# A change to a kernel

A Trainium2 kernel in raw Bass. Each change is traced through the code before it is run; then its result is given, and at the end why.

## The inputs

From the reference program:

~~~python
kernel_name = 'mk_recurrent_d4_jaxref_r8_51d1ce'
~~~

The reference program's inputs, by name, type and shape:

~~~text
L0_attn_x: float32 [16, 256, 128]
L0_attn_mask: bool [256, 256]
L0_attn_Wq: float32 [128, 128]
L0_attn_Wk: float32 [128, 128]
L0_attn_Wv: float32 [128, 128]
L0_attn_Wout: float32 [128, 128]
L0_ffn_Win: float32 [128, 64]
L0_ffn_bin_: float32 [64]
L0_ffn_W1: float32 [64, 16]
L0_ffn_b1: float32 [64, 16]
L0_ffn_W2: float32 [64, 16]
L0_ffn_b2: float32 [64]
L0_ffn_Wout: float32 [64, 128]
L0_ffn_bout: float32 [128]
L1_attn_W_q: float32 [128, 128]
L1_attn_b_q: float32 [128]
L1_attn_W_k: float32 [128, 128]
L1_attn_b_k: float32 [128]
L1_attn_W_v: float32 [128, 128]
L1_attn_b_v: float32 [128]
L1_attn_W_o: float32 [128, 128]
L1_attn_b_o: float32 [128]
L1_ffn_Ws: float32 [8, 128]
L1_ffn_bs: float32 [8]
L1_ffn_W1: float32 [8, 128, 128]
L1_ffn_b1: float32 [8, 128]
L1_ffn_W2: float32 [8, 128, 128]
L1_ffn_b2: float32 [8, 128]
L2_attn_ln_g: float32 [128]
L2_attn_ln_b: float32 [128]
L2_attn_W_in: float32 [128, 512]
L2_attn_conv_w: float32 [256, 1, 4]
L2_attn_conv_b: float32 [256]
L2_attn_W_xp: float32 [256, 40]
L2_attn_W_dt: float32 [8, 256]
L2_attn_dt_bias: float32 [256]
L2_attn_A_log: float32 [256, 16]
L2_attn_D_skip: float32 [256]
L2_attn_W_out: float32 [256, 128]
L2_ffn_Wr: float32 [128, 16]
L2_ffn_br: float32 [16]
L2_ffn_W1: float32 [16, 128, 512]
L2_ffn_b1: float32 [16, 512]
L2_ffn_W2: float32 [16, 512, 128]
L2_ffn_b2: float32 [16, 128]
L3_attn_Wq: float32 [128, 128]
L3_attn_bq: float32 [128]
L3_attn_Wk: float32 [128, 128]
L3_attn_bk: float32 [128]
L3_attn_Wv: float32 [128, 128]
L3_attn_bv: float32 [128]
L3_attn_Wg: float32 [128, 1]
L3_attn_bg: float32 [1]
L3_ffn_wqkv: float32 [2, 128, 1536]
L3_ffn_q_scale: float32 [2, 64]
L3_ffn_k_scale: float32 [2, 64]
L3_ffn_wo: float32 [2, 512, 128]
L3_ffn_ln_g: float32 [2, 128]
L3_ffn_ln_b: float32 [2, 128]
L3_ffn_w1: float32 [2, 128, 682]
L3_ffn_b1: float32 [2, 682]
L3_ffn_w2: float32 [2, 341, 128]
L3_ffn_b2: float32 [2, 128]
~~~

## The kernel

This version passes the check below. Parts that the changes do not touch are left out, as marked.

~~~python
import concourse.bass as bass
from concourse import mybir
from contextlib import ExitStack
from collections import namedtuple
import numpy as np
F32 = mybir.dt.float32
BF16 = mybir.dt.bfloat16
ALU = mybir.AluOpType
ACT = mybir.ActivationFunctionType
AX = mybir.AxisListType
D = 128
SEQ = 256
NB = 2
# ... lines 14 to 16 left out
NA, NR = 2, 4
# ... lines 18 to 44 left out
CONSTS = [("ident", 128), ("mean", 128), ("centre", 128), ("ones", 128), ("before", 128), ("sumsel", 128), ("bd8", 128), ("bd32", 128),
          ("unpad", NA * 128), ("kmask", 2), ("kadd", 4), ("decrow", SEQ), ("dectok", 2), ("rank8", E1), ("rank16", E2),
          ("dist", 2 * SEQ), ("qcos", SEQ), ("qsin", SEQ), ("kcos", SEQ), ("ksin", SEQ),
# ... lines 48 to 61 left out
class Link:
    def __init__(self, eng, sem):
        self.eng, self.sem, self.n = eng, sem, 0
    def __call__(self, ins):
        self.n += 1
        ins.then_inc(self.sem, 1)
        self.eng.wait_ge(self.sem, self.n)
        return ins
# ... lines 70 to 86 left out
LN_SEMS = "ln_centred ln_square ln_var ln_rstd xn_ready "
GATE_SEMS = "gate_log gate_arg gate_sigmoid "
LINKS = "act_link dve_link pool_link "
# ... lines 90 to 100 left out
def ln_scalar(nc, act, s, c, PB, link, n=0):
# ... lines 102 to 108 left out
def ln_vector(nc, dve, s, c, dst, PB, link, n=0):
# ... lines 110 to 113 left out
        link(nc.vector.scalar_tensor_tensor(out=u, in0=PB[:, 2 + h, 0:T // 2], scalar=c.eps, in1=u, op0=ALU.add, op1=ALU.mult))
        link(nc.vector.scalar_tensor_tensor(out=u, in0=u, scalar=-3.0, in1=r, op0=ALU.add, op1=ALU.mult))
        last = nc.vector.scalar_tensor_tensor(out=dst[:, half], in0=PB[:, h, 0:T // 2], scalar=-0.5, in1=u, op0=ALU.mult, op1=ALU.mult)
# ... lines 117 to 119 left out
    link(nc.vector.scalar_tensor_tensor(out=tmp, in0=tmp, scalar=-2.0, in1=recip, op0=ALU.add, op1=ALU.mult))
# ... lines 121 to 126 left out
def gate_exp(nc, act, s, c, n=0):
# ... lines 128 to 130 left out
def gate_scalar(nc, act, s, c, link, n=0):
    gate_log(nc, s, c, link)
    gate_exp(nc, act, s, c, n)
def gate_times(nc, c, link):
    link(nc.vector.tensor_tensor(c.lnc[:], c.S[:], c.Y[:], ALU.mult))
def gate_vector(nc, dve, s, c, link, n=0):
    gate_times(nc, c, link)
    gate_finish(nc, dve, s, c, link, n)
def gate_finish(nc, dve, s, c, link, n=0):
# ... lines 140 to 147 left out
ATT_SEMS = ("scores_ready max_taken turned qm_ready st_ready exp_done weighed_dve weighed_pool q_ready k_ready v_ready q_copied "
            "k0_copied k1_copied v_copied ctx_ready ctx_copied den_ready den_logged recip_ready z_ready att_ready att_done ")
BATCHES = NA * NB * 2
STBANKS = 3
PSLOTS = 3 * NR
SHIFT = 30.0
def batch(n):
    return n // (2 * NB), n // 2 % NB, n % 2
def att_buffers(nc, ctx, tag, **more):
    return buffers(nc, ctx, tag, QP=[NA, T], KP=[NA, 2, T], QM=[2, SEQ], PT=[PSLOTS, 2, SEQ], OS=[NA, T], LG=[T], RG=[NA, T],
# ... lines 158 to 162 left out
        if a == 0:
            for t in range(TT):
                last = nc.tensor.matmul(PB[:, 4, t * 128:(t + 1) * 128], c.XN[:, t * 128:(t + 1) * 128], w.v,
                                        start=True, stop=True)
            last.then_inc(s.v_ready, 1)
def att_tensor(nc, pe, s, c, w, b, PB, w_out, masked, beside=None):
    VT, MXP = c.VT, c.MXP
    def scores(n):
        a, sq, i = batch(n)
        if n == 0:
            pe.wait_ge(s.q_copied, 1)
            pe.wait_ge(s.k0_copied, 2)
        if n:
            pe.wait_ge(s.max_taken, 2 * n)
        for qt in range(2):
            q0 = sq * SEQ + qt * 128
            for r in range(NR):
                rows = slice(32 * r, 32 * r + 32)
                last = nc.tensor.matmul(PB[:, r, qt * SEQ:(qt + 1) * SEQ], b.QP[rows, a, q0:q0 + 128],
                                        b.KP[rows, a, i, sq * SEQ:(sq + 1) * SEQ], start=True, stop=True)
        last.then_inc(s.scores_ready, 1)
    def turn_max(n):
        pe.wait_ge(s.max_taken, 2 * n + 2)
        if n >= 3:
            pe.wait_ge(s.ctx_copied, (n - 1) // 2)
        for qt in range(2):
            last = nc.tensor.transpose(PB[:, 7, SEQ + qt * 128:SEQ + qt * 128 + 128], MXP[:, n % 2, qt, :], c.ident)
        last.then_inc(s.turned, 1)
    def scores_turned(n, pair):
        a, sq, i = batch(n)
        first = NR * n + 2 * pair
        if pair == 0:
            pe.wait_ge(s.qm_ready, n + 1)
        if n == 0 and pair == 0:
            pe.wait_ge(s.v_copied, 1)
            pe.wait_ge(s.q_copied, 2)
            pe.wait_ge(s.k1_copied, 2)
        if first >= 2:
            pe.wait_ge(s.exp_done, first - 1)
        for kt in range(2):
            k0 = sq * SEQ + kt * 128
            for u in (first, first + 1):
                rows = slice(32 * (u % NR), 32 * (u % NR) + 32)
                last = nc.tensor.matmul(PB[:, 4 + u % STBANKS, kt * SEQ:(kt + 1) * SEQ], b.KP[rows, a, i, k0:k0 + 128],
                                        b.QM[rows, n % 2, :], start=True, stop=True)
        last.then_inc(s.st_ready, 2)
# ... lines 209 to 216 stand in the diff
            for kt in range(2):
                for r in range(NR):
                    last = nc.tensor.matmul(PB[32 * r:32 * r + 32, 7, 0:SEQ], VT[:, 2 * sq + kt, 8 * a + 2 * r + i, :],
                                            b.PT[:, (NR * (2 * j + i) + r) % PSLOTS, kt, :], start=i == 0 and kt == 0,
                                            stop=i == 1 and kt == 1, tile_position=(0, 32 * r))
        last.then_inc(s.ctx_ready, 1)
    def totals(a):
        pe.wait_ge(s.ctx_copied, 2 * (a + 1))
        nc.tensor.matmul(PB[:, a, :], c.sumsel, b.OS[:, a, :], start=True, stop=True).then_inc(s.den_ready, 1)
    scores(0)
    for n in range(BATCHES):
        turn_max(n)
        if n + 1 < BATCHES:
            scores(n + 1)
        else:
            totals(0)
            if beside:
                beside(0)
        scores_turned(n, 0)
        if n and n % 2 == 0:
            values(n // 2 - 1)
        scores_turned(n, 1)
    values(BATCHES // 2 - 1)
    if beside:
        beside(1)
    totals(1)
    if beside:
        beside(2)
    for a in range(NA):
        pe.wait_ge(s.z_ready, a + 1)
        if a == 0:
            pe.wait_ge(s.exp_done, NR * BATCHES)
        last = nc.tensor.matmul(PB[:, 4, :], w_out[:, a * 128:(a + 1) * 128], b.Z[:, a, :], start=a == 0, stop=a == NA - 1)
    last.then_inc(s.att_ready, 1)
def copy_query(nc, act, s, b, PB, a, bias):
    act.wait_ge(s.q_ready, a + 1)
    nc.scalar.activation(b.QP[:, a, :], PB[:, 5 * a, :], ACT.Identity, scale=float(DH) ** -0.5,
                         bias=0.0 if bias is None else bias[:, a:a + 1]).then_inc(s.q_copied, 1)
def copy_keys_scalar(nc, act, s, c, b, PB, kadd):
    act.wait_ge(s.k_ready, 2)
    for i in range(2):
        nc.scalar.activation(b.KP[:, 1, i, :], PB[:, 6, :], ACT.Identity, scale=c.kmask[:, i:i + 1],
                             bias=kadd[:, 2 + i:3 + i]).then_inc(s.k1_copied, 1)
def copy_keys_vector(nc, dve, s, c, b, PB, kadd):
    dve.wait_ge(s.k_ready, 1)
    for i in range(2):
        nc.vector.tensor_scalar(b.KP[:, 0, i, :], PB[:, 1, :], c.kmask[:, i:i + 1], kadd[:, i:i + 1],
                                ALU.mult, ALU.add).then_inc(s.k0_copied, 1)
def copy_values(nc, dve, s, c, w, PB, masked):
    dve.wait_ge(s.v_ready, 1)
    for i in range(2):
        dst = c.VT[:, :, i::2, DH * i:DH * i + DH]
        src = PB[:, 4, :].rearrange("p (t h i d) -> p i t h d", t=TT, i=2, d=DH)[:, i]
        if masked:
            bias = w.bv.rearrange("p (h i d) -> p i h d", i=2, d=DH)[:, i].unsqueeze(1).broadcast_to([128, TT, NH // 2, DH])
# ... lines 272 to 275 left out
def att_scalar(nc, act, s, c, b, PB, link, beside=None):
    def exps(u):
        act.wait_ge(s.st_ready, u + 1)
        if u >= PSLOTS:
            act.wait_ge(s.ctx_ready, (u - PSLOTS) // (2 * NR) + 1)
        nc.scalar.activation(b.PT[:, u % PSLOTS].rearrange("p k q -> p (k q)"), PB[:, 4 + u % STBANKS, :],
                             ACT.Exp).then_inc(s.exp_done, 1)
    def copy_context(j):
        act.wait_ge(s.ctx_ready, j + 1)
        nc.scalar.activation(b.OS[:, j // NB, j % NB * SEQ:(j % NB + 1) * SEQ], PB[:, 7, 0:SEQ], ACT.Copy).then_inc(s.ctx_copied, 1)
    def invert(a):
        act.wait_ge(s.den_ready, a + 1)
        nc.scalar.activation(b.LG[:], PB[:, a, :], ACT.Ln).then_inc(s.den_logged, 1)
        act.wait_ge(s.den_logged, a + 1)
        nc.scalar.activation(b.RG[:, a, :], b.LG[:], ACT.Exp, scale=-1.0).then_inc(s.recip_ready, 1)
        act.wait_ge(s.recip_ready, a + 1)
    for n in range(BATCHES):
        exps(NR * n)
        exps(NR * n + 1)
        if n and n % 2 == 0:
            copy_context(n // 2 - 1)
        exps(NR * n + 2)
        exps(NR * n + 3)
    invert(0)
    if beside:
        beside(0)
    copy_context(BATCHES // 2 - 1)
    if beside:
        beside(1)
    invert(1)
    if beside:
        beside(2)
def att_vector(nc, dve, s, c, b, PB, link, masked, before=None, beside=None):
    def take_max(n):
        dve.wait_ge(s.scores_ready, n + 1)
        dst = c.MXP[:, n % 2].rearrange("p t (r c) -> p r t c", c=32)
        for pair in range(2):
            nc.vector.tensor_reduce(dst[:, 2 * pair:2 * pair + 2, :, 16 + n % 2],
                                    PB[:, 2 * pair:2 * pair + 2, :].rearrange("p r (t k) -> p r t k", k=SEQ),
                                    AX.X, ALU.max).then_inc(s.max_taken, 1)
    def add_max(n):
        a, sq, i = batch(n)
        dve.wait_ge(s.turned, n + 1)
        if n == 0 or n == 4:
            dve.wait_ge(s.q_copied, a + 1)
        if n >= 2:
            dve.wait_ge(s.st_ready, NR * (n - 1))
# ... lines 323 to 345 stand in the diff
        beside()
    for a in range(NA):
        dve.wait_ge(s.recip_ready, a + 1)
        divide(nc, b.Z[:, a, :], b.OS[:, a, :], PB[:, a, :], b.RG[:, a, :], b.DT[:], link).then_inc(s.z_ready, 1)
        dve.wait_ge(s.z_ready, a + 1)
L0_SEMS = LN_SEMS + ATT_SEMS + GATE_SEMS + LINKS + "in_ready hid_scalar hid_vector ffn_ready y_ready xT_ready x_ready "
def layer0(nc, c, w, PB):
    with ExitStack() as ctx:
        s = semaphores(nc, ctx, L0_SEMS)
        b = att_buffers(nc, ctx, "l0", H=[8, T])
        with nc.Block() as block:
            @block.tensor
            def _(pe):
                for t in range(TT):
                    last = nc.tensor.transpose(PB[:, 2, t * 128:(t + 1) * 128], c.XI0[:, t, :], c.ident)
                last.then_inc(s.xT_ready, 1)
                pe.wait_ge(s.x_ready, 1)
                ln_tensor(nc, pe, s, c, c.X[:], PB)
                keep_warm(nc, c, PB)
                def ffn(part):
                    if part == 0:
                        nc.tensor.matmul(PB[:, 2, :], w.win, c.XN[:], start=True, stop=True).then_inc(s.in_ready, 1)
                    elif part == 1:
                        for n, i in enumerate((1, 3, 5, 7)):
                            pe.wait_ge(s.hid_vector, n + 1)
                            nc.tensor.matmul(PB[:, 3, :], w.w2[:, i * 128:(i + 1) * 128], b.H[:, i, :],
                                             start=n == 0, stop=False).then_inc(s.ffn_ready, 1)
                    else:
                        for n, i in enumerate((0, 2, 4, 6)):
                            pe.wait_ge(s.hid_scalar, n + 1)
                            nc.tensor.matmul(PB[:, 3, :], w.w2[:, i * 128:(i + 1) * 128], b.H[:, i, :],
                                             start=False, stop=n == 3).then_inc(s.ffn_ready, 1)
                pe.wait_ge(s.xn_ready, 1)
                att_project(nc, pe, s, c, w, PB)
                att_tensor(nc, pe, s, c, w, b, PB, w.out, False, ffn)
            @block.scalar
            def _(act):
                link = Link(act, s.act_link)
                act.preload_act_table_set(EXP_LN)
                ln_scalar(nc, act, s, c, PB, link)
                def hidden_layer(part):
                    for i in ((0, 2), (4, 6), ())[part]:
                        act.wait_ge(s.hid_vector, 4)
                        nc.scalar.activation(b.H[:, i, :], PB[:, 2, :], ACT.Relu, scale=w.w1c[:, i:i + 1],
                                             bias=w.b1c[:, i:i + 1]).then_inc(s.hid_scalar, 1)
                for a in range(NA):
                    copy_query(nc, act, s, b, PB, a, None)
# ... lines 393 to 397 left out
            def _(dve):
                link = Link(dve, s.dve_link)
# ... lines 400 to 419 left out
L1_SEMS = (LN_SEMS + LINKS + "q_ready qf_relu qf_ready kv_ready kv_biased kf_ready kvsum_ready "
           "kvsum_masked num_ready den_ready recip_ready ctx_scaled att_ready att_done ones_set "
           "logits_ready logits_shifted route_exp pmax_ready route_ready pmaxT_ready routeT_ready xp_ready "
           "routeT_copied keep_ready hid_ready hid_done ffn_ready y_ready count_ready count_taken yT_ready saved next_loaded ")
def layer1(nc, c, w, r, it, x, x_mid, s_mid, PB):
    with ExitStack() as ctx:
        s = semaphores(nc, ctx, L1_SEMS)
        b = buffers(nc, ctx, "l1", QF=[T], KV=[TT, 257], KM=[NB, 128], KS=[NB, 128], RG=[T], LG=[T], CT=[T], DN=[T],
                    LO=[TT, E1], EX=[TT, E1], OH=[TT, E1], WK=[TT, E1], M1=[TT], SM=[TT], PX=[TT, 128],
                    XP=[T], OT=[T], PEN=[T, BF16], H=[2, T])
        with nc.Block() as block:
            @block.tensor
            def _(pe):
# ... lines 433 to 445 left out
                for sq in range(NB):
                    for t in range(2):
                        last = nc.tensor.matmul(PB[:, 4 + sq, 0:129], b.KV[:, 2 * sq + t, 0:128], b.KV[:, 2 * sq + t, 128:257],
# ... lines 449 to 459 left out
                for t in range(TT):
                    o = PB[:, 1, t * E1:(t + 1) * E1]
                    nc.tensor.matmul(o, c.before, b.OH[:, t, :], start=True, stop=t == 0)
# ... lines 463 to 469 left out
                for sq in range(NB):
                    last = nc.tensor.matmul(PB[:, 6, sq * SEQ:(sq + 1) * SEQ], b.KM[:, sq, :], b.QF[:, sq * SEQ:(sq + 1) * SEQ],
                                            start=True, stop=True)
                last.then_inc(s.num_ready, 1)
                for sq in range(NB):
                    last = nc.tensor.matmul(PB[:, 7, sq * SEQ:(sq + 1) * SEQ], b.KS[:, sq, :], b.QF[:, sq * SEQ:(sq + 1) * SEQ],
# ... lines 476 to 479 left out
                for e in range(E1 + 1):
# ... lines 481 to 484 left out
                    if e < E1:
# ... lines 486 to 488 left out
                        nc.tensor.matmul(PB[:, 4 + e % 2, :], c.identb[0:E1, e:e + 1].broadcast_to([E1, 128]), b.PEN[0:E1, :],
# ... lines 490 to 498 left out
                last.then_inc(s.yT_ready, 1)
            @block.scalar
            def _(act):
                link = Link(act, s.act_link)
# ... lines 503 to 519 left out
            def _(dve):
                link = Link(dve, s.dve_link)
                ln_vector(nc, dve, s, c, c.XN[:], PB, link).then_inc(s.xn_ready, 1)
                dve.wait_ge(s.logits_ready, 1)
                link(nc.vector.tensor_tensor(b.LO[:], PB[:, 0, 0:TT * E1].rearrange("p (t e) -> p t e", e=E1),
                                             w.bs.unsqueeze(1).broadcast_to([128, TT, E1]), ALU.add))
                link(nc.vector.tensor_reduce(b.M1[:], b.LO[:], AX.X, ALU.max))
                nc.vector.tensor_tensor(b.LO[:], b.LO[:], b.M1[:].unsqueeze(2).broadcast_to([128, TT, E1]),
# ... lines 528 to 530 left out
                link(nc.vector.tensor_tensor(b.WK[:], b.OH[:], c.rank8.unsqueeze(1).broadcast_to([128, TT, E1]), ALU.mult))
                link(nc.vector.tensor_reduce(b.M1[:], b.WK[:], AX.X, ALU.max))
                nc.vector.tensor_tensor(b.OH[:], b.WK[:], b.M1[:].unsqueeze(2).broadcast_to([128, TT, E1]),
# ... lines 534 to 536 left out
                link(nc.vector.tensor_tensor(b.KV[:, :, 0:256], PB[:, 2:4, :].rearrange("p a (t k) -> p (a t) k", k=256),
                                             w.bkv.unsqueeze(1).broadcast_to([128, TT, 256]), ALU.add))
# ... lines 539 to 545 left out
                nc.vector.tensor_copy(b.PX[:], b.SM[:].unsqueeze(2).broadcast_to([128, TT, 128])).then_inc(s.pmax_ready, 1)
                dve.wait_ge(s.kvsum_ready, 1)
                for sq in range(NB):
                    nc.vector.tensor_tensor(b.KM[:, sq, :], PB[:, 4 + sq, 0:128], c.bd8, ALU.mult)
                    last = nc.vector.tensor_scalar(b.KS[:, sq, :], c.bd8, PB[:, 4 + sq, 128:129], None, ALU.mult)
# ... lines 551 to 554 left out
                nc.vector.tensor_scalar(b.PEN[0:E1, :], b.OT[0:E1, :], -1.0, BIG, ALU.add, ALU.mult).then_inc(s.keep_ready, 1)
                dve.wait_ge(s.count_ready, 1)
                link(nc.vector.tensor_tensor(b.WK[:], PB[:, 1, 0:TT * E1].rearrange("p (t e) -> p t e", e=E1),
                                             r.base[:].unsqueeze(1).broadcast_to([128, TT, E1]), ALU.add))
# ... lines 559 to 570 left out
                dve.wait_ge(s.yT_ready, 1)
                nc.vector.tensor_copy(r.y[:, bass.ts(it, TT), :], PB[:, 0, :].rearrange("p (t d) -> p t d", d=D))
            @block.sync
            def _(sp):
                sp.dma_start(c.XI0[:], x[bass.ts(it + 1, T), :].rearrange("(t p) d -> p t d", p=128)).then_inc(s.next_loaded, 16)
# ... lines 576 to 579 left out
                sp.wait_ge(s.next_loaded, 16)
            @block.gpsimd
            def _(pool):
                nc.gpsimd.memset(b.KV[:, :, 256:257].rearrange("p t o -> p (t o)"), 1.0).then_inc(s.ones_set, 1)
                pool.wait_ge(s.qf_relu, 1)
                nc.gpsimd.tensor_tensor(b.QF[:].rearrange("p (s n) -> p s n", n=SEQ), b.QF[:].rearrange("p (s n) -> p s n", n=SEQ),
                                        c.decrow.unsqueeze(1).broadcast_to([128, NB, SEQ]), ALU.mult).then_inc(s.qf_ready, 1)
        clear(nc, s)
def place_tokens(nc, c, r, soft, tiles, x_mid, s_mid, y_mid):
    with ExitStack() as ctx:
# ... lines 590 to 593 left out
        with nc.Block() as block:
            @block.vector
            def _(dve):
                link = Link(dve, s.dve_link)
# ... lines 598 to 600 left out
                link(nc.vector.tensor_tensor(r.route[:], r.route[:], off[:].unsqueeze(1).broadcast_to([128, tiles, E1]), ALU.mult))
# ... lines 602 to 616 left out
ROUTE_SEMS = (LN_SEMS + GATE_SEMS + LINKS + "loaded0 loaded1 saved0 saved1 y_turned y_taken x_gated logits_ready logits_shifted route_exp "
              "route_ready count_ready count_taken idx_ready rows_turned rows_copied "
              "zero_set tails_ready padded ")
def layer2_route(nc, c, w, r, soft, x_mid, s_mid, y_mid, xn_mid, xs_mid, PB):
    with ExitStack() as ctx:
# ... lines 622 to 629 left out
        spread = lambda x, k: x.unsqueeze(2).broadcast_to([128, TT, k])
        def of(i):
            return c._replace(X=b.X[:, i % 2, :], S=b.SI[:, i % 2, :], XN=b.XN[:, i % 2, :])
        with nc.Block() as block:
            @block.sync
            def _(sp):
# ... lines 636 to 642 left out
                sp.dma_start(xs_mid[E2 * REGION:, :].rearrange("(t p) d -> p t d", p=128),
                             b.ZR[:].unsqueeze(1).broadcast_to([128, SPARE, 128])).then_inc(s.padded, 16)
                for i in range(CHUNKS):
                    sp.wait_ge(s.x_gated, i + 1)
# ... lines 647 to 662 left out
            def _(pe):
                def turn(i):
                    pe.wait_ge(loaded[i % 2], 48 * (i // 2 + 1))
                    if i:
                        pe.wait_ge(s.y_taken, i)
# ... lines 668 to 682 left out
                def counts(k):
# ... lines 684 to 687 left out
                    nc.tensor.matmul(PB[:, 6, 0:TT * E2], c.before, each, start=True, stop=True)
                    nc.tensor.matmul(PB[:, 6, TT * E2:2 * TT * E2], c.ones, each, start=True, stop=True).then_inc(s.count_ready, 1)
                for i in range(CHUNKS + 1):
# ... lines 691 to 695 left out
                    if i < CHUNKS:
                        pe.wait_ge(s.x_gated, i + 1)
                        ln_tensor(nc, pe, s, c, of(i).X, PB[:, 1:5], i)
            @block.scalar
            def _(act):
                link = Link(act, s.act_link)
                act.preload_act_table_set(EXP_LN)
                for i in range(CHUNKS + 1):
                    if i < CHUNKS:
                        act.wait_ge(s.y_taken, i + 1)
# ... lines 706 to 714 left out
                    if i < CHUNKS:
                        gate_exp(nc, act, s, c, i)
                        ln_scalar(nc, act, s, c, PB[:, 1:5], link, i)
            @block.vector
            def _(dve):
                link = Link(dve, s.dve_link)
                rank = c.rank16.unsqueeze(1).broadcast_to([128, TT, E2])
                def select(k):
# ... lines 723 to 725 left out
                    link(nc.vector.tensor_tensor(b.LO[:], PB[:, 5, 0:TT * E2].rearrange("p (t e) -> p t e", e=E2),
                                                 w.br.unsqueeze(1).broadcast_to([128, TT, E2]), ALU.add))
# ... lines 728 to 743 left out
                def place(k):
# ... lines 745 to 763 left out
                    link(nc.vector.tensor_tensor(r.gate[:, :, tiles], r.gate[:, :, tiles],
                                                 b.SM[:].unsqueeze(1).broadcast_to([128, 2, TT]), ALU.mult))
                nc.vector.memset(r.gate[:, :, TT * CHUNKS:], 0.0)
                link(nc.vector.tensor_copy(r.base[:, 0, :], c.expert))
                for i in range(CHUNKS + 1):
                    if i < CHUNKS:
                        dve.wait_ge(s.y_turned, i + 1)
                        nc.vector.tensor_copy(c.Y[:], PB[:, 0, :]).then_inc(s.y_taken, 1)
                        dve.wait_ge(s.y_taken, i + 1)
# ... lines 773 to 775 left out
                    if i < CHUNKS:
                        gate_finish(nc, dve, s, of(i), link, i)
                        dve.sem_inc(s.x_gated, 1)
# ... lines 779 to 786 left out
                full = c.full.unsqueeze(1).broadcast_to([128, E2, TOKENS // 128])
                tile = c.tile.unsqueeze(2).broadcast_to([128, TILES, E2])
                ends = b.EN[:].unsqueeze(1).broadcast_to([128, TILES, E2])
                link(nc.vector.tensor_tensor(b.CT[:], r.base[:, TT, :], c.expert, ALU.subtract))
                link(nc.vector.tensor_tensor(b.NF[:], b.CT[:].unsqueeze(2).broadcast_to([128, E2, TOKENS // 128]), full, ALU.is_gt))
# ... lines 792 to 806 left out
                link(nc.vector.tensor_tensor(b.PG[:], b.FP[:].unsqueeze(2).broadcast_to([128, pairs, E2]),
                                             c.expert.unsqueeze(1).broadcast_to([128, pairs, E2]), ALU.is_ge))
                link(nc.vector.tensor_tensor(b.PG[:], b.PG[:], b.SD[:].unsqueeze(1).broadcast_to([128, pairs, E2]), ALU.mult))
# ... lines 810 to 827 left out
MIX_SEMS = (LN_SEMS + LINKS + "xn_loaded0 xn_loaded1 xn_loaded2 s_stored rows_loaded0 rows_loaded1 first_loaded0 first_loaded1 second_loaded0 second_loaded1 tile_stored0 tile_stored1 rows_ready rows_taken hid_ready hid_done out_ready out_taken "
            "taps_ready xm_ready xz_ready z_copied conv_ready x_copied silu_x xd_ready bc_copied dt_ready dt_raw dt_u dt_error dt_log delta_ready drive_ready "
            "b_spread b_copied c_spread c_copied pads_set delta_spread drive_spread decay_ready drive_done state_ready part_ready y_added "
            "y_taken y_gated mamba_ready s_added ")
# ... lines 832 to 835 left out
def layer2_mix(nc, c, w, wf, r, xn_mid, s_mid, xs_mid, ys_mid, PB):
    with ExitStack() as ctx:
# ... lines 838 to 852 left out
        with nc.Block() as block:
# ... lines 854 to 894 left out
            def _(pe):
                def head(k, step):
# ... lines 897 to 902 left out
                    elif step == 1:
# ... lines 904 to 907 left out
                    elif step == 3 or step == 4:
# ... lines 909 to 914 left out
                    elif step == 5 or step == 6:
# ... lines 916 to 927 left out
                    elif step == 8:
# ... lines 929 to 933 left out
                    elif step == 9 or step == 10:
# ... lines 935 to 940 left out
                    elif step == 11:
# ... lines 942 to 944 left out
                    elif step == 12:
# ... lines 946 to 969 left out
                def add_states(k, q):
                    h, i, _ = place(2 * q)
                    pe.wait_ge(s.part_ready, PAIRS * k + 2 * q + 2)
                    if i == 0 and (k or h):
                        pe.wait_ge(s.y_taken, 2 * k + h)
# ... lines 975 to 1041 left out
            def _(act):
                link = Link(act, s.act_link)
                act.preload_act_table_set(EXP_LN)
                def head(k, step):
# ... lines 1046 to 1049 left out
                    elif step == 1:
# ... lines 1051 to 1054 left out
                    elif step == 3 or step == 4:
# ... lines 1056 to 1060 left out
                    elif step == 5 or step == 6:
                        h = step - 5
                        if k >= 2 and h == 0:
                            act.wait_ge(s.y_taken, 2 * (k - 1))
# ... lines 1065 to 1067 left out
                    elif step == 7:
# ... lines 1069 to 1073 left out
                    elif step == 8:
                        act.wait_ge(s.xd_ready, k + 1)
                        nc.scalar.activation(b.BC[0:96, :], PB[0:96, LANE, :], ACT.Copy).then_inc(s.bc_copied, 1)
                    elif step == 9 or step == 10:
# ... lines 1078 to 1085 left out
                    elif step == 11:
# ... lines 1087 to 1090 left out
                    elif step == 12:
# ... lines 1092 to 1140 left out
            def _(dve):
                link = Link(dve, s.dve_link)
                def head(k, step):
# ... lines 1144 to 1153 left out
                    elif step == 11:
                        dve.wait_ge(s.dt_u, k + 1)
                        nc.vector.scalar_tensor_tensor(out=b.EE[:], in0=b.UU[:], scalar=-1.0, in1=b.EE[:], op0=ALU.add, op1=ALU.subtract).then_inc(s.dt_error, 1)
                    elif step == 13:
# ... lines 1158 to 1161 left out
                def drive(k, n):
# ... lines 1163 to 1168 left out
                    nc.vector.tensor_tensor(b.DB[:, g % 2], PB[:, PAIR0:PAIR0 + 2, :], b.BT[:, k % 2, :].unsqueeze(1).broadcast_to([128, 2, T]),
# ... lines 1170 to 1176 left out
                def take_sums(k, h):
# ... lines 1178 to 1180 left out
                    nc.vector.scalar_tensor_tensor(out=b.YG[:, h, :], in0=b.XC[:, k % 2, h, :], scalar=w.dskip[:, h:h + 1], in1=PB[:, SUMS, :],
                                                   op0=ALU.mult, op1=ALU.add).then_inc(s.y_taken, 1)
# ... lines 1183 to 1188 left out
                nc.vector.tensor_tensor(taps, taps, w.win[:, 0:DI].unsqueeze(1).broadcast_to([128, TAPS, DI]), ALU.mult).then_inc(s.taps_ready, 1)
# ... lines 1190 to 1194 left out
                            take_sums(k - 1, 1)
                        if n == 10:
                            take_sums(k, 0)
                        drive(k, n)
                        if k and n == 3:
                            add_input(k - 1)
                        if k + 1 < CHUNKS:
                            head(k + 1, n)
                take_sums(CHUNKS - 1, 1)
                add_input(CHUNKS - 1)
            @block.gpsimd
            def _(pool):
                def drives(k):
                    pool.wait_ge(s.delta_ready, k + 1)
                    pool.wait_ge(s.silu_x, k + 1)
                    if k >= 2:
                        pool.wait_ge(s.drive_done, PAIRS * (k - 1))
                    nc.gpsimd.tensor_tensor(b.DU[:, k % 2], b.DL[:, k % 2], b.XC[:, k % 2], ALU.mult).then_inc(s.drive_ready, 1)
                def gated(k, h):
                    pool.wait_ge(s.y_taken, 2 * k + h + 1)
                    pool.wait_ge(s.silu_x, k + 1)
                    nc.gpsimd.tensor_tensor(b.YG[:, h, :], b.YG[:, h, :], b.ZS[:, k % 2, h, :], ALU.mult).then_inc(s.y_gated, 1)
                nc.gpsimd.memset(b.XM[:, :, 0:TAPS - 1], 0.0)
                nc.gpsimd.memset(b.DA[:].rearrange("p a k (s t) -> p (a k s) t", t=SEQ)[:, :, 0:1], 0.0).then_inc(s.pads_set, 1)
                drives(0)
                for k in range(CHUNKS):
                    for n in range(PAIRS):
                        g = PAIRS * k + n
                        if n == 0:
                            pool.wait_ge(s.c_copied, k + 1)
                        if k and n == 2:
                            gated(k - 1, 1)
                        if n == 10:
                            gated(k, 0)
                        pool.wait_ge(s.state_ready, g + 1)
                        nc.gpsimd.tensor_tensor(b.ST[:, g % RING], b.ST[:, g % RING], b.CT[:, k % 2, :].unsqueeze(1).broadcast_to([128, 2, T]),
                                                ALU.mult).then_inc(s.part_ready, 1)
                        if n == 13 and k + 1 < CHUNKS:
                            drives(k + 1)
                gated(CHUNKS - 1, 1)
        clear(nc, s)
def load_gated(nc, sp, c, chunk, x_mid, s_mid, loaded):
    sp.dma_start(c.SI0[:], s_mid[bass.ts(chunk, 128), :]).then_inc(loaded, 16)
    sp.dma_start(c.X1[:], x_mid[bass.ts(chunk, 128), :]).then_inc(loaded, 16)
def gather_mixed(nc, pool, c, r, ys_mid, gathered):
    for a in range(2):
# ... lines 1241 to 1266 stand in the diff
                sp.wait_ge(s.x_gated, 1)
                load_gated(nc, sp, c, it + 1, x_mid, s_mid, s.next_loaded)
                sp.wait_ge(s.next_loaded, 32)
            @block.tensor
            def _(pe):
                pe.wait_ge(s.y_mixed, 1)
                for t in range(TT):
                    last = nc.tensor.transpose(PB[:, 6, t * 128:(t + 1) * 128], b.YM[:, 0, t, :], c.ident)
                last.then_inc(s.yT_ready, 1)
                keep_warm(nc, c, PB)
                pe.wait_ge(s.x_gated, 1)
                ln_tensor(nc, pe, s, c, c.X[:], PB)
                keep_warm(nc, c, PB)
                pe.wait_ge(s.xn_ready, 1)
                nc.tensor.matmul(PB[:, 2, :], w.grow, c.XN[:], start=True, stop=True)
                for t in range(TT):
                    last = nc.tensor.matmul(PB[:, 3, t:t + 1], c.XN[:, t * 128:(t + 1) * 128], w.gcol, start=True, stop=True)
                last.then_inc(s.gate_ready, 1)
                att_project(nc, pe, s, c, w, PB)
                pe.wait_ge(s.gate_raw, 1)
                att_tensor(nc, pe, s, c, w, b, PB, c.unpad, True)
            @block.scalar
            def _(act):
                link = Link(act, s.act_link)
                act.preload_act_table_set(EXP_LN)
                act.wait_ge(s.y_taken, 1)
                gate_scalar(nc, act, s, c, link)
                ln_scalar(nc, act, s, c, PB, link)
                act.wait_ge(s.gate_raw, 1)
                link(nc.scalar.activation(b.GU[:], b.GA[:], ACT.Abs))
                link(nc.scalar.activation(b.GU[:], b.GU[:], ACT.Exp, scale=-1.0))
                act.preload_act_table_set(LN)
                nc.scalar.activation(b.GU[:], b.GU[:], ACT.Ln, bias=c.one).then_inc(s.gate_exp, 1)
                act.preload_act_table_set(EXP_LN)
                for a in range(NA):
                    copy_query(nc, act, s, b, PB, a, c.bqs)
                act.wait_ge(s.gate_u, 1)
                nc.scalar.activation(b.GI[:], b.GU[:, T:T + TT], ACT.Exp).then_inc(s.gi_ready, 1)
                link(nc.scalar.activation(b.GJ[:], b.GU[:, 0:T], ACT.Exp))
                nc.scalar.activation(b.PJ[:], b.GJ[:], ACT.Exp, scale=-float(np.log(SEQ - 2)), bias=c.pow).then_inc(s.gi_ready, 1)
                copy_keys_scalar(nc, act, s, c, b, PB, w.ka)
                att_scalar(nc, act, s, c, b, PB, link)
            @block.vector
            def _(dve):
                link = Link(dve, s.dve_link)
                nc.vector.tensor_tensor(b.YM[:], c.YG[:], r.gate[:, :, bass.ts(it, TT)].unsqueeze(3).broadcast_to([128, 2, TT, 128]),
                                        ALU.mult).then_inc(s.dve_link, 1)
                link.n += 1
                dve.wait_ge(s.dve_link, link.n)
                nc.vector.tensor_tensor(b.YM[:, 0], b.YM[:, 0], b.YM[:, 1], ALU.add).then_inc(s.y_mixed, 1)
                nc.vector.tensor_copy(c.X[:], c.X1[:])
                dve.wait_ge(s.yT_ready, 1)
                nc.vector.tensor_copy(c.Y[:], PB[:, 6, :]).then_inc(s.y_taken, 1)
                dve.wait_ge(s.y_taken, 1)
                gate_vector(nc, dve, s, c._replace(S=c.SI0), link)
                dve.sem_inc(s.x_gated, 1)
                ln_vector(nc, dve, s, c, c.XN[:], PB, link).then_inc(s.xn_ready, 1)
                dve.wait_ge(s.gate_ready, 1)
                nc.vector.tensor_scalar(b.GA[:, 0:T], PB[:, 2, :], w.bg, None, ALU.add)
                nc.vector.tensor_scalar(b.GA[:, T:T + TT], PB[:, 3, 0:TT], w.bg, None, ALU.add).then_inc(s.gate_raw, 1)
                copy_keys_vector(nc, dve, s, c, b, PB, w.ka)
                copy_values(nc, dve, s, c, w, PB, True)
                dve.wait_ge(s.gate_raw, 1)
                dve.wait_ge(s.gate_exp, 1)
# ... lines 1331 to 1357 stand in the diff
                        pt = b.PT[:, u % PSLOTS]
                        nc.gpsimd.tensor_tensor(pt, pt, b.PEN[:, 2 * sq:2 * sq + 2, :], ALU.mult).then_inc(s.weighed_pool, 1)
        clear(nc, s)
L3F_SEMS = (LN_SEMS + GATE_SEMS + LINKS + "pad_set shift_done raw_ready squared multiplied norm_ready norm_taken rnorm_ready "
            "first_turned second_turned both_ready v_ready v_copied win_ready win_max win_exped win_recip prob_ready probT_ready "
            "probT_copied ctx_ready ctx_copied o_ready x_added hn_ready gate_in_ready gelu_done val_ready hid_ready "
            "out_ready layer_done x_done xT_ready x_copied x_stored places_copied ")
NW = SEQ // WIN
SCORES = 4
SCORE_BANKS = (0, 1, 5, 7)
NT = LI // 128
FT = [(0, 128), (128, 128), (256, HIDL - 256)]
def layer3_ffn(nc, c, ws, r, soft, it, out, ys_mid, PB):
    with ExitStack() as ctx:
        s = record(**semaphores(nc, ctx, L3F_SEMS)._asdict(), gathered=soft.soft0)
        b = buffers(nc, ctx, "l3f", HS=[NB, SEQ], HN=[T], SQ=[2, 2, T], CS=[2, 4, T], NR=[2, T], RN=[2, T],
                    QK=[2 * NT, T], VL=[NB, 3, LI], MX=[NW], MN=[SCORES, NW], SM=[NW], RS=[SCORES, NW], PP=[SCORES, T], PT=[2, T], OF=[NT, T],
                    G=[3, T], HH=[3, T])
        F = c.XN
        U, A, P = 2 * NT, NT * NB, NT
        VALUES = ((0, 1), (2, 3), (4,), (5,))
        with nc.Block() as block:
            @block.tensor
            def _(pe):
                for l in range(DEPTH):
                    w, u0, a0 = ws[l], l * U, l * A
                    pe.wait_ge(s.shift_done, 2 * l + 1)
                    hs = b.HS[:].rearrange("p s t -> p (s t)")
                    for i in range(P + 1):
                        if i < P:
                            for half in range(2):
                                u = 2 * i + half
                                if i >= 2:
                                    pe.wait_ge(s.multiplied, u0 + u - 3)
                                nc.tensor.matmul(PB[:, 2 * (i % 2) + half, :], w.qkv[:, u * 128:(u + 1) * 128], hs, start=True, stop=True).then_inc(s.raw_ready, 1)
                            for u in VALUES[i]:
                                sq, o = divmod(u, 3)
                                if u >= 2:
                                    pe.wait_ge(s.v_copied, NB * 3 * l + u - 1)
                                t0 = sq * SEQ + o * WIN
                                nc.tensor.matmul(PB[:, 6 + u % 2, :], hs[:, t0:t0 + 128], w.qkv[:, 2 * LI:3 * LI], start=True, stop=True).then_inc(s.v_ready, 1)
                        if i:
                            v = i - 1
                            if v >= 2:
                                pe.wait_ge(s.norm_taken, l * P + v - 1)
                            for half in range(2):
                                pe.wait_ge(s.squared, u0 + 2 * v + half + 1)
                                last = nc.tensor.matmul(PB[:, 4 + v % 2, :], c.bd32, b.SQ[:, v % 2, half, :], start=half == 0, stop=half == 1)
                            last.then_inc(s.norm_ready, 1)
                    def scores(m):
                        g, sq = m // 4, m // 2 % 2
                        for half in range(2):
                            for win in range(NW):
                                for e in range(2):
                                    for h in range(2):
                                        r = 32 * (2 * e + h)
                                        q0 = sq * SEQ + win * WIN
# ... lines 1415 to 1421 left out
                    for m in range(A + 4):
# ... lines 1423 to 1445 left out
                        if 0 <= v < A:
                            hp, sq = 2 * (v // 4) + v % 2, v // 2 % 2
                            if sq == 0 and hp >= 2:
# ... lines 1449 to 1451 left out
                            for win in range(NW):
                                for h in range(2):
                                    f0 = (2 * hp + h) * LD
                                    o0 = sq * SEQ + win * WIN
                                    last = nc.tensor.matmul(PB[LD * h:LD * h + LD, k, o0:o0 + WIN], b.VL[:, sq, max(win - 1, 0), f0:f0 + LD],
                                                            b.PT[:, v % 2, win * 128 + h * WIN:win * 128 + h * WIN + WIN],
# ... lines 1458 to 1479 left out
            def _(act):
                link = Link(act, s.act_link)
                act.preload_act_table_set(EXP_LN)
                for l in range(DEPTH):
                    w, u0, a0 = ws[l], l * U, l * A
                    for i in range(P + 1):
                        if i < P:
# ... lines 1487 to 1492 left out
                            for u in VALUES[i]:
                                sq, o = divmod(u, 3)
                                act.wait_ge(s.v_ready, NB * 3 * l + u + 1)
                                nc.scalar.activation(b.VL[:, sq, o, :], PB[:, 6 + u % 2, :], ACT.Copy).then_inc(s.v_copied, 1)
                        if i:
                            v = i - 1
                            act.wait_ge(s.norm_ready, l * P + v + 1)
                            nc.scalar.activation(b.NR[:, v % 2, :], PB[:, 4 + v % 2, :], ACT.Relu, bias=c.normlow).then_inc(s.norm_taken, 1)
                            act.wait_ge(s.norm_taken, l * P + v + 1)
                            link(nc.scalar.activation(b.NR[:, v % 2, :], b.NR[:, v % 2, :], ACT.Ln, scale=NORM_SCALE, bias=c.normhigh))
                            if v >= 2:
                                act.wait_ge(s.both_ready, l * P + v - 1)
                            nc.scalar.activation(b.RN[:, v % 2, :], b.NR[:, v % 2, :], ACT.Exp, scale=-0.5, bias=c.lnnorm).then_inc(s.rnorm_ready, 1)
                    for m in range(A + 4):
                        v = m - 4
                        if v >= 0:
# ... lines 1509 to 1511 left out
                            nc.scalar.activation(b.PT[:, v % 2, :], PB[:, 2 + v % 2, :], ACT.Copy).then_inc(s.probT_copied, 1)
# ... lines 1513 to 1529 left out
            def _(dve):
                link = Link(dve, s.dve_link)
# ... lines 1532 to 1536 left out
                two = lambda x: x.unsqueeze(1).broadcast_to([128, NB, SEQ])
                for l in range(DEPTH):
# ... lines 1539 to 1542 left out
                    for i in range(P + 1):
                        if i < P:
                            cos, sin = (c.kcos, c.ksin) if i % 2 else (c.qcos, c.qsin)
                            for half in range(2):
# ... lines 1547 to 1550 left out
                                for j, table in enumerate((cos, sin)):
                                    last = nc.vector.scalar_tensor_tensor(out=seq(b.CS[:, i % 2, 2 * half + j, :]), in0=seq(PB[:, 2 * (i % 2) + half, :]),
                                                                          scalar=scale, in1=two(table), op0=ALU.mult, op1=ALU.mult)
                                last.then_inc(s.multiplied, 1)
                        if i:
# ... lines 1556 to 1559 left out
                            nc.vector.tensor_tensor(b.QK[:, 2 * v:2 * v + 2, :], b.CS[:, v % 2, 0:3:2, :], b.RN[:, v % 2, :].unsqueeze(1).broadcast_to([128, 2, T]),
# ... lines 1561 to 1606 left out
            def _(pool):
# ... lines 1608 to 1610 left out
                for l in range(DEPTH):
# ... lines 1612 to 1617 left out
                    for m in range(A):
                        pool.wait_ge(s.win_recip, l * A + m + 1)
                        pp = b.PP[:, m % SCORES, :].rearrange("p (w k) -> p w k", k=128)
                        nc.gpsimd.tensor_tensor(pp, pp, b.RS[:, m % SCORES, :].unsqueeze(2).broadcast_to([128, NW, 128]),
# ... lines 1622 to 1627 left out
def network(nc, x, consts, w0, w1, w2, w2f, w3, w3f, out):
    tokens = out.shape[0]
    chunks = tokens // T
    with ExitStack() as ctx:
# ... lines 1632 to 1656 left out
        with ExitStack() as first:
# ... lines 1658 to 1660 left out
            with ExitStack() as pro:
                s = semaphores(nc, pro, "x_loaded loaded exped folded fold_ready dve_link pool_link")
                with nc.Block() as block:
# ... lines 1664 to 1681 left out
                    def _(dve):
                        link = Link(dve, s.dve_link)
                        dve.wait_ge(s.loaded, 16 * len(pieces + early))
                        w2 = v0.w2.rearrange("p (i d) -> p i d", d=128)
                        nc.vector.tensor_tensor(w2, w2, v0.w2c.unsqueeze(2).broadcast_to([128, 8, 128]), ALU.mult)
# ... lines 1687 to 1697 left out
                    def _(pool):
                        link = Link(pool, s.pool_link)
# ... lines 1700 to 1736 left out
def constants():
# ... lines 1738 to 1743 left out
    k["before"] = p[:, None] < p[None, :]
# ... lines 1745 to 1750 left out
    for a in range(NA):
        for r in range(NR):
# ... lines 1753 to 1756 left out
    k["decrow"] = np.broadcast_to(dec, (128, SEQ))
    k["dectok"] = dec.reshape(2, 128).T
    k["rank8"] = np.broadcast_to(np.arange(E1, 0, -1), (128, E1))
    k["rank16"] = np.broadcast_to(np.arange(E2, 0, -1), (128, E2))
    q = np.arange(2)[None, :, None] * 128 + p[:, None, None]
    k["dist"] = (2.0 - np.abs(q - np.arange(SEQ)[None, None, :])).reshape(128, 2 * SEQ)
# ... lines 1763 to 1775 left out
    k["expert"] = np.broadcast_to(np.arange(E2) * REGION, (128, E2))
# ... lines 1777 to 1779 left out
    k["tile"] = np.broadcast_to(np.arange(TILES), (128, TILES))
    k["full"] = np.broadcast_to(np.arange(TOKENS // 128) * 128, (128, TOKENS // 128))
# ... lines 1782 to 1793 left out
def head_pairs(a):
    out = np.zeros((a.shape[0], NA, NR, 32), a.dtype)
    out[:, :, :, :2 * DH] = a.reshape(a.shape[0], NA, NR, 2 * DH)
# ... lines 1797 to 1806 left out
def layouts(i):
    rep = lambda a: np.broadcast_to(a, (128, a.size))
# ... lines 1809 to 1831 left out
    w3 = dict(q=head_pairs(i["L3_attn_Wq"]), k=head_pairs(i["L3_attn_Wk"]), v=i["L3_attn_Wv"], bv=rep(i["L3_attn_bv"]),
              bq=head_pairs(i["L3_attn_bq"][None]).reshape(NA, 128).T,
              gcol=i["L3_attn_Wg"], grow=np.broadcast_to(i["L3_attn_Wg"], (D, 128)), bg=rep(i["L3_attn_bg"]))
    ka = np.zeros((NA, 2, NR, 32), np.float32)
    for n in range(2):
        ka[:, n, :, DH * n:DH * n + DH] = i["L3_attn_bk"].reshape(NA, NR, 2, DH)[:, :, n]
# ... lines 1838 to 1867 left out
~~~

## The check

Each version is built for the chip and then run in the instruction-level simulator with its race detector on. The run must end, and the outputs must be finite and agree with the reference within bounds. A version can fail by a data race, a semaphore race, a deadlock, NaN or inf, wrong values, a read of memory that it has not written, or a refusal by the build. The simulator fills memory that was never written with NaN and refuses most reads of bytes that still belong to an earlier tile.

## Change 1, to the kernel above

~~~diff
--- before.py
+++ after.py
@@ -209,8 +209,8 @@
     def values(j):
         a, sq = divmod(j, NB)
         if masked:
-            pe.wait_ge(s.weighed_dve, NR + 2 * j + 1)
-            pe.wait_ge(s.weighed_pool, (NR - 1) * (2 * j + 1))
+            pe.wait_ge(s.weighed_dve, 2 * j + 2)
+            pe.wait_ge(s.weighed_pool, (NR - 1) * (2 * j + 2))
         else:
             pe.wait_ge(s.exp_done, 2 * NR * (j + 1))
         for i in range(2):
@@ -323,23 +323,23 @@
         nc.vector.tensor_tensor(b.QM[:, n % 2, :], b.QP[:, a, sq * SEQ:(sq + 1) * SEQ], PB[:, 7, SEQ:2 * SEQ],
                                 ALU.add).then_inc(s.qm_ready, 1)
     def weigh(n):
-        for r in range(NR) if n == 0 else (NR - 1,):
-            u = NR * n + r
-            dve.wait_ge(s.exp_done, u + 1)
-            pt = b.PT[:, u % PSLOTS]
-            nc.vector.tensor_tensor(pt, pt, b.PEN[:, 2 * batch(n)[1]:2 * batch(n)[1] + 2, :], ALU.mult).then_inc(s.weighed_dve, 1)
+        u = NR * n + NR - 1
+        dve.wait_ge(s.exp_done, u + 1)
+        pt = b.PT[:, u % PSLOTS]
+        nc.vector.tensor_tensor(pt, pt, b.PEN[:, 2 * batch(n)[1]:2 * batch(n)[1] + 2, :], ALU.mult).then_inc(s.weighed_dve, 1)
     take_max(0)
     if before:
-        before(0)
+        before(-1)
     for n in range(BATCHES):
         add_max(n)
-        if masked and n >= 2:
+        if masked and n >= 2 and n != 3:
             weigh(n - 1)
         if n + 1 < BATCHES:
             take_max(n + 1)
-        if masked and n == 0:
-            before(1)
-            weigh(0)
+        if masked and n < 4:
+            before(n)
+        if masked and n % 2 and n < 4:
+            weigh(n - 1)
     if masked:
         weigh(BATCHES - 1)
     if beside:
@@ -1241,26 +1241,30 @@
         for t in range(TT):
             pool.indirect_dma_start(out=c.YG[:, a, t, :], out_offset=None, in_=ys_mid,
                                     in_offset=bass.IndirectOffsetOnAxis(ap=r.places[:, a, t:t + 1], axis=0)).then_inc(gathered, 16)
-L3_SEMS = LN_SEMS + ATT_SEMS + GATE_SEMS + LINKS + "y_mixed yT_ready y_taken x_gated next_loaded gate_ready gate_raw gate_exp gate_u gi_ready gi_negated pen_dve pen_pool "
+L3_SEMS = LN_SEMS + ATT_SEMS + GATE_SEMS + LINKS + "y_mixed yT_ready y_taken x_gated next_loaded gate_ready gate_raw gate_exp gate_u gi_ready gi_negated pen_products pen_ready "
 def layer3_attention(nc, c, w, r, it, x_mid, s_mid, PB):
     with ExitStack() as ctx:
         s = semaphores(nc, ctx, L3_SEMS)
         b = att_buffers(nc, ctx, "l3", PEN=[TT, SEQ], T1=[TT, SEQ], T2=[TT, SEQ], GA=[T + TT], GU=[T + TT], GJ=[T], AJ=[T],
                         PJ=[T], GI=[TT], NI=[TT], YM=[2, TT, 128])
-        def penalties(eng, sq, link):
+        def span(sq):
             both, gates = slice(2 * sq, 2 * sq + 2), slice(sq * SEQ, (sq + 1) * SEQ)
-            two = lambda x: x[:, gates].unsqueeze(1).broadcast_to([128, 2, SEQ])
+            return both, gates, lambda x: x[:, gates].unsqueeze(1).broadcast_to([128, 2, SEQ])
+        def gate_products(sq):
+            both, gates, two = span(sq)
             for t in (2 * sq, 2 * sq + 1):
-                eng.tensor_scalar(b.T2[:, t, :], b.AJ[:, gates], b.GI[:, t:t + 1], 1.0, ALU.add, ALU.min)
-                last = eng.tensor_scalar(b.T1[:, t, :], b.AJ[:, gates], b.NI[:, t:t + 1], 0.0, ALU.add, ALU.max)
-            link(last)
-            eng.tensor_tensor(b.T1[:, both], b.T1[:, both], two(b.AJ), ALU.mult)
-            link(eng.tensor_tensor(b.T2[:, both], b.T2[:, both], two(b.GJ), ALU.mult))
-            eng.tensor_tensor(b.T1[:, both], b.T1[:, both], b.T2[:, both], ALU.add)
-            link(eng.tensor_tensor(b.PEN[:, both], c.dist.rearrange("p (t q) -> p t q", q=SEQ), two(b.PJ), ALU.add))
-            link(eng.tensor_scalar(b.PEN[:, both], b.PEN[:, both], 1e-32, 1.0, ALU.max, ALU.min))
-            link(eng.tensor_tensor(b.PEN[:, both], b.PEN[:, both], b.T1[:, both], ALU.mult))
-            return eng.tensor_scalar(b.PEN[:, both], b.PEN[:, both], 1e-32, None, ALU.max)
+                nc.vector.scalar_tensor_tensor(out=b.T2[:, t, :], in0=b.AJ[:, gates], scalar=b.GI[:, t:t + 1], in1=b.GJ[:, gates],
+                                               op0=ALU.add, op1=ALU.mult)
+                last = nc.vector.scalar_tensor_tensor(out=b.T1[:, t, :], in0=b.AJ[:, gates], scalar=b.NI[:, t:t + 1], in1=b.AJ[:, gates],
+                                                      op0=ALU.add, op1=ALU.mult)
+            return last
+        def penalties(sq, link):
+            both, gates, two = span(sq)
+            nc.vector.tensor_tensor(b.PEN[:, both], c.dist.rearrange("p (t q) -> p t q", q=SEQ), two(b.PJ), ALU.add)
+            link(nc.vector.tensor_tensor(b.T2[:, both], b.T2[:, both], two(b.GJ), ALU.min))
+            link(nc.vector.scalar_tensor_tensor(out=b.T1[:, both], in0=b.T1[:, both], scalar=0.0, in1=b.T2[:, both], op0=ALU.max, op1=ALU.add))
+            link(nc.vector.scalar_tensor_tensor(out=b.PEN[:, both], in0=b.PEN[:, both], scalar=1.0, in1=b.T1[:, both], op0=ALU.min, op1=ALU.mult))
+            return nc.vector.tensor_scalar(b.PEN[:, both], b.PEN[:, both], 1e-32, None, ALU.max)
         with nc.Block() as block:
             @block.sync
             def _(sp):
@@ -1331,27 +1335,25 @@
                 nc.vector.scalar_tensor_tensor(out=b.GU[:], in0=b.GA[:], scalar=0.0, in1=b.GU[:], op0=ALU.min,
                                                op1=ALU.subtract).then_inc(s.gate_u, 1)
                 def penalty(part):
-                    if part == 0:
+                    if part < 0:
                         dve.wait_ge(s.gi_ready, 2)
                         nc.vector.tensor_scalar(b.NI[:], b.GI[:], -1.0, None, ALU.mult)
                         nc.vector.tensor_scalar(b.AJ[:], b.GJ[:], -1.0, 1.0, ALU.mult, ALU.add).then_inc(s.gi_negated, 1)
                         dve.wait_ge(s.gi_negated, 1)
+                    elif part % 2 == 0:
+                        gate_products(part // 2).then_inc(s.pen_products, 1)
                     else:
-                        penalties(nc.vector, 0, link).then_inc(s.pen_dve, 1)
-                        dve.wait_ge(s.pen_dve, 1)
+                        dve.wait_ge(s.pen_products, part // 2 + 1)
+                        penalties(part // 2, link).then_inc(s.pen_ready, 1)
+                        dve.wait_ge(s.pen_ready, part // 2 + 1)
                 att_vector(nc, dve, s, c, b, PB, link, True, penalty)
                 dve.wait_ge(s.att_ready, 1)
                 link(nc.vector.tensor_copy(c.S[:], PB[:, 4, :]))
             @block.gpsimd
             def _(pool):
-                link = Link(pool, s.pool_link)
-                pool.wait_ge(s.gi_negated, 1)
-                pool.wait_ge(s.gi_ready, 2)
-                penalties(nc.gpsimd, 1, link).then_inc(s.pen_pool, 1)
-                pool.wait_ge(s.pen_pool, 1)
-                pool.wait_ge(s.pen_dve, 1)
-                for n in range(1, BATCHES):
+                for n in range(BATCHES):
                     sq = batch(n)[1]
+                    pool.wait_ge(s.pen_ready, sq + 1)
                     for r in range(NR - 1):
                         u = NR * n + r
                         pool.wait_ge(s.exp_done, u + 1)
~~~

### Trace

1. The diff in order.
- `values(j)`: the masked thresholds become `weighed_dve >= 2j+2` and `weighed_pool >= 3(2j+2)`.
- `weigh(n)`: DVE weighs only r=3 of each batch (PT slot `(4n+3)%12`); the calls move, and `before` is called with -1 and then with 0..3.
- `L3_SEMS`: `pen_dve pen_pool` become `pen_products pen_ready`.
- `penalties`: split into `gate_products` and `penalties`, DVE only, over T1, T2, PEN, AJ, GI, NI, GJ, PJ.
- `penalty(part)`: re-dispatched on the new part numbers.
- Pool: its penalty work and four waits go, its loop starts at n=0, and it waits on `pen_ready` per batch.

2. Call order on DVE, with BATCHES = 2·2·2 = 8.
- n=0: add_max(0), take_max(1), before(0).
- n=1: add_max(1), take_max(2), before(1), weigh(0).
- n=2: add_max(2), weigh(1), take_max(3), before(2).
- n=3: add_max(3), `n != 3` skips, take_max(4), before(3), weigh(2).
- n=4: add_max(4), weigh(3), take_max(5).
- n=5..7: weigh(4..6). After the loop, weigh(7).

Is a batch weighed twice or missed? Batches 0..7 each appear once, in ascending order, so `weighed_dve` equals n+1 after batch n.

3. Thresholds in `values`. values(j) reads batches 2j and 2j+1. DVE reaches 2j+2 only after weigh(2j+1). Pool adds three per batch, from n=0, so 3(2j+2) follows both batches. For j=0 these are 2 and 6; for j=3 they are 8 and 24, which are exactly the totals (8 and 8·3). Every r is covered: 0..2 on Pool, 3 on DVE.

4. Can the later weighing stall the ring? PE n=2 sits in values(0) between its two `scores_turned(2, …)`.
- It needs weigh(0), which waits `exp_done >= 4`: exps 0..3 need `st_ready` 4, given by PE n=0.
- It needs weigh(1) in DVE n=2, which waits `exp_done >= 8`: `st_ready` 8 comes from PE n=1.
- add_max(2) ahead of it needs `turned` 3, which PE issues before values(0), and `st_ready >= 4`. turn_max(2) needs `max_taken` 6, from take_max(2) in DVE n=1, ahead of penalties(0).
- Pool needs `pen_ready` 1, from DVE n=1.

values(0) is reached and released.

5. The next tight place is DVE n=3, where take_max(4) precedes weigh(2). take_max(4) waits `scores_ready` 5; PE scores(4) follows turn_max(3), which waits `max_taken` 8 (take_max(3), DVE n=2) and `ctx_copied >= 1`. copy_context(0) comes after exps 8 and 9 and needs `ctx_ready` 1, from values(0), already released. add_max(3) needs `turned` 4 and `st_ready` 8, both available. weigh(2) needs `exp_done` 12: exps 10 and 11 follow copy_context(0), with `st_ready` 12 from scores_turned(2,1), which only waits `exp_done` 9. No cycle forms.

6. PE n=4: scores_turned(4,0) waits `qm_ready` 5 and `exp_done` 15. Exps 12..15 need `ctx_ready` (u-12)//8+1 = 1. values(1) waits 4 and 12: weigh(3) is in DVE n=4 after add_max(4), and Pool batches 2 and 3 need `pen_ready` 2, from DVE n=3. From n=5 on the DVE pattern is the former add_max(n), weigh(n-1), take_max(n+1). The last values(3) gets weigh(7) and Pool n=7. The ring drains.

7. Could ACT overwrite a PT slot still being weighed? u=12 reuses slot 0 after `ctx_ready` 1, meaning values(0) ended, and that waited for both weighers of batches 0 and 1. u=20 reuses slot 8 after `ctx_ready` 2, hence after batches 2 and 3. Safe.

8. The removed Pool waits were `gi_negated`, `gi_ready`, `pen_pool`, `pen_dve`. Pool now reads only PT and PEN. `pool.wait_ge(s.pen_ready, sq + 1)` orders PEN: sq=0 needs 1, sq=1 needs 2, and the later return to sq=0 needs 1 again, which holds. Pool r=0..2 and DVE r=3 touch different slots.

9. DVE hazards inside the new functions. The Trainium skill's VectorE page says the drain does not make a same-engine read-after-write safe, so each pair needs a wait.
- NI and AJ: `gi_negated` is on the second write. ScalarE/VectorE/GpSimdE queues are strict FIFO by the PSUM page, and the NI write is the earlier instruction.
- GI, GJ and PJ: before(-1) waits `gi_ready` 2; GJ is linked before PJ.
- T1 and T2: four unlinked writes with distinct slices; `pen_products` rides the last, and penalties waits for it.
- In penalties, the PEN sum is unlinked, but two linked instructions follow before PEN is read. T2 is linked before T1 uses it, T1 before PEN, and PEN before the final max.
- The final max carries `pen_ready`, waited for on DVE before weigh.

T1 and T2 for sq=1 use tiles 2 and 3, disjoint from sq=0.

10. Does the algebra hold? Formerly T2 was min(AJ+GI,1)·GJ; now it is min((AJ+GI)·GJ, GJ), equal because GJ is an exponential and positive. T1 was max(AJ-GI,0)·AJ; now it is max((AJ-GI)·AJ,0), equal for AJ = 1-GJ ≥ 0, as GJ is a sigmoid. The inner lower clamp 1e-32 on dist+PJ is gone: a negative value times nonnegative T1 is ≤ 0, and the closing `1e-32, None, ALU.max` lifts it. Formerly 1e-32·T1 with T1 about at most 1 was lifted to the same number. If GJ rounds above 1, the change is around 1e-7 times a distance, negligible.

11. Legality. `scalar_tensor_tensor` with a `[P,1]` scalar `b.GI[:, t:t + 1]` and two SBUF tensors, also in place, matches forms elsewhere. The buffers are full 128-partition tiles, so start quadrants agree. Three-dimensional slices and the `two(b.GJ)` broadcast go into `tensor_tensor`. Two semaphore names replace two, and no buffer grows.

12. Does layer 0 meet `before(-1)`? Its DVE lines are left out. The calls before(0..3) are under `masked`, and its hidden layer hangs on `in_ready`, which PE raises only at n=7, so it cannot sit in `before`, which runs ahead of the loop. Nothing printed points to a `before` there.

13. Weighing: the riskiest new access is Pool's read of PEN for batch 0, closed by `pool.wait_ge(s.pen_ready, sq + 1)`. The riskiest ordering is weigh(2) after take_max(4), closed in step 5. No fault stands, so a pass is forecast, with a little doubt for the unseen lines.

Verdict before the run: it passes the check (chance of passing: 93 in 100).

### Result

The version passed the check. It also gave the right result on a Trainium2 chip.

## Why change 1 passed

A near version read memory that it had not written, or went out of bounds:

~~~text
RuntimeError: Attempt to read data for sbuf tensor l3_PEN (id: 134) accessed memory that's potentially conflicting with
  - l2_UU (line 73, 
~~~

From that version to this one:

~~~diff
--- before.py
+++ after.py
@@ -333,5 +333,5 @@
     for n in range(BATCHES):
         add_max(n)
-        if masked and n >= 2:
+        if masked and n >= 2 and n != 3:
             weigh(n - 1)
         if n + 1 < BATCHES:
@@ -339,6 +339,6 @@
         if masked and n < 4:
             before(n)
-        if masked and n == 1:
-            weigh(0)
+        if masked and n % 2 and n < 4:
+            weigh(n - 1)
     if masked:
         weigh(BATCHES - 1)
~~~

The easiest place to break is DVE's first read of `b.PEN[:, 2:4]`. That half belongs to sq=1. Its first DVE reader is `weigh(2)`, since `batch(2)` gives sq=1, and its only writer is now `penalties(1)`, called by `before(3)`.

In the near version, n=3 met plain `if masked and n >= 2:` and ran `weigh(2)` right after `add_max(3)`, ahead of `before(3)` in DVE's own program. `weigh` waits only for `exp_done`, so no semaphore could supply the missing write. The message fits: a read of `l3_PEN` hit bytes still belonging to an earlier tile, `l2_UU`. It names no instruction. DVE's `weigh(2)` is the likely reader, because Pool's sq=1 reads are held by `pool.wait_ge(s.pen_ready, sq + 1)`, here 2.

`n != 3` skips that call, and `if masked and n % 2 and n < 4:` places `weigh(0)` after `before(1)` and `weigh(2)` after `before(3)`. There `dve.wait_ge(s.pen_ready, part // 2 + 1)` also makes DVE wait for the last PEN write. The deciding rule, write each PEN half before its first reader on either engine, follows from the code and the message. The moved call does not stall: exps 10 and 11 need only `st_ready`, and `values(0)` has been released by then.

The trace in hindsight. The forecast was right. Step 2 decided it: it wrote out before(3), then weigh(2), at n=3. Step 9 added the `pen_ready` wait before weigh.

The trace did not single out DVE's first sq=1 read of PEN. Steps 8 and 13 put the PEN risk on Pool, and step 5 tested the moved weigh(2) only for deadlock, so the reason for `n != 3` stayed unstated. The recounts hold: 2 and 6 for values(0), 8 and 24 for values(3), `exp_done` 9 for scores_turned(2,1). The result settles the stall doubts of steps 4 to 6 for this run. Step 12 rested partly on left-out layer 0 lines.

To carry over. When a buffer is now filled in pieces inside an unrolled loop, list for each piece the iteration that writes it and the first read on every engine. A reader in the writer's own program, which waits only on another semaphore, comes after the write only if its place in that program puts it there, and it still needs a wait or an explicit drain between the two.
